# A change to a kernel

A Trainium2 kernel in raw Bass. Each change is traced through the code before it is run; then its result is given, and at the end why.

## The inputs

The reference program's inputs, by name, type and shape:

~~~text
x: float32 [50000, 256]
src: int32 [12500]
dst: int32 [12500]
L0_gnn_W: float32 [256, 8, 32]
L0_gnn_att_src: float32 [8, 32]
L0_gnn_att_dst: float32 [8, 32]
L0_gnn_bias: float32 [256]
L1_gnn_thetas: float32 [3, 256, 256]
L1_gnn_phis: float32 [3, 256, 256]
L1_gnn_gammas: float32 [3, 256]
L1_gnn_betas: float32 [3, 256]
~~~

## The kernel

This version passes the check below. Parts that the changes do not touch are left out, as marked.

~~~python
from contextlib import ExitStack
import struct
import concourse.bass as bass
from concourse import mybir
from concourse.alu_op_type import AluOpType as ALU
ACT = mybir.ActivationFunctionType
AX = mybir.AxisListType
F32 = mybir.dt.float32
I32 = mybir.dt.int32
P = 128
N = 50000
E = 12500
# ... lines 13 to 15 left out
L = 3
G = 4
SUP = G * P
NS = -(-E // SUP)
# ... lines 20 to 48 left out
def gnn(nc, x, src, dst, w, att_src, att_dst, bias, theta_t, phi_t, gammas, betas, out):
    ctx = ExitStack()
    with ctx:
# ... lines 52 to 65 left out
        agg_dram = [nc.dram_tensor(f"agg{l}", (EP, D), F32).ap() for l in range(L - 1)]
# ... lines 67 to 69 left out
        def part_of(lo, n, rows=P):
            assert lo + n <= ARENA
            return arena[0:rows, lo:lo + n]
        ident = sb("ident", [P, P])
# ... lines 74 to 82 left out
        gb = sb("gb", [P, 2, L, 2])
# ... lines 84 to 171 left out
        s_near_got = [sem(f"near_got_{b}") for b in range(3)]
# ... lines 173 to 177 left out
        s_far_got = [sem(f"far_got_{b}") for b in range(3)]
        s_far_done = sem("far_done")
        s_near_done = sem("near_done")
        s_conv_scan = sem("conv_scan")
# ... lines 182 to 267 left out
        RC = 3
        conv_in = part_of(0, 6144).rearrange("p (b a g f) -> p b a g f", b=RC, a=2, g=G)
# ... lines 270 to 274 left out
        thp = part_of(18432, 3072).rearrange("p (l a k f) -> p l a k f", l=L, a=2, k=2)
# ... lines 276 to 300 left out
        def in_steps(stages, count):
            for s in range(count + max(lag for lag, _ in stages)):
                for lag, f in stages:
                    if 0 <= s - lag < count:
                        f(s - lag)
# ... lines 306 to 331 left out
        def setup_pool(pl):
            pl.memset(sort_buf[0], PAD_KEY).then_inc(s_key_pad, 1)
            pl.memset(ident[:, :], 0.0).then_inc(s_const, 1)
            pl.memset(signs[:, :, :], 1.0).then_inc(s_const, 1)
            pl.wait_ge(s_const, 2)
            pl.affine_select(out=ident[:, :], in_=ident[:, :], compare_op=ALU.not_equal, fill=1.0, base=0,
# ... lines 338 to 494 left out
        def sort_pe(pe):
            pe.wait_ge(s_const, 3)
            pe.wait_ge(s_signs, SIGNS)
            for c, k in enumerate((0, 2, 3, 4, 5, 6, 7, 8)):
                pe.transpose(bank[7][:, c:c + 1], signs[0:1, k, :], ident[0:1, 0:1]).then_inc(s_sign_col, 1)
            for i, (n, cur) in enumerate(SORT_MARKS):
                pe.wait_ge(s_sort, n)
                for k in range(2):
                    pe.transpose(turned_keys[i % 2][:, k * P:(k + 1) * P], sort_buf[cur][:, k * P:(k + 1) * P], ident[:, :]).then_inc(s_sort_turned, 1)
# ... lines 504 to 532 left out
        def lists_pe(pe):
# ... lines 534 to 537 left out
            for k in range(2):
                pe.transpose(bank[0][:, k * P:(k + 1) * P], ext[:, k, 1:P + 1], ident[:, :]).then_inc(s_lists_turned, 1)
            for k in range(2):
                pe.transpose(bank[0][:, (2 + k) * P:(3 + k) * P], low_f[:, k, :], ident[:, :]).then_inc(s_lists_turned, 1)
            pe.wait_ge(s_lists, 1)
            for k in range(2):
                pe.transpose(bank[1][:, k * P:(k + 1) * P], end_id[:, k, :], ident[:, :]).then_inc(s_lists_turned, 1)
# ... lines 545 to 574 left out
        def first_pe(pe):
            pe.wait_ge(s_const, 3)
            pe.wait_ge(s_decoded, 8)
            pe.transpose(bank[4][0:1, 0:P], ext[:, 1, 1:2], ident[:, :]).then_inc(s_first_turned, 1)
# ... lines 579 to 609 left out
        def pre_load(a, use):
            g = group_at(use)
            rows, p, r = node_rows(g)
# ... lines 613 to 615 left out
            a.dma_start(pre[0:p, b, 0:r, :], x[rows, :].rearrange("(p r) f -> p r f", r=r)).then_inc(s_rows_in[b], 16)
# ... lines 617 to 623 left out
        def pre_store(a, g):
            rows, p, r = node_rows(g)
            stored = s_big_stored[g - PRE_SORT] if in_big(g) else s_rows_stored[ring_use(g) % PRE_RING]
            a.wait_ge(s_pre_normed, g + 1)
            a.dma_start(x1_dram[rows, :].rearrange("(p r) f -> p r f", r=r), pre_rows(g)[0:p, 0:r, :]).then_inc(stored, 16)
# ... lines 629 to 676 left out
        def pre_stats(v, g):
            rows, p, r = node_rows(g)
# ... lines 679 to 692 left out
        def pre_std(a, g):
            rows, p, r = node_rows(g)
# ... lines 695 to 698 left out
        def pre_finish(v, g):
            rows, p, r = node_rows(g)
            b, e = g % PRE_RING, g % 2
            near, off, d = recip_ps[0:p, 0:r], offset_ps[0:p, 0:r], step[0:p, 0:r]
# ... lines 703 to 705 left out
            v.reciprocal(near, std[0:p, e, 0:r]).then_inc(s_pre_newton, 1)
            v.wait_ge(s_pre_newton, newtons(g) + 1)
            v.scalar_tensor_tensor(d, mv[0:p, e, 0:r, 1], EPS, near, ALU.add, ALU.mult).then_inc(s_pre_newton, 1)
            v.scalar_tensor_tensor(off, mv[0:p, e, 0:r, 0], -1.0, near, ALU.mult, ALU.mult).then_inc(s_pre_newton, 1)
            v.wait_ge(s_pre_newton, newtons(g) + 2)
            v.scalar_tensor_tensor(d, d, -0.5, near, ALU.mult, ALU.mult).then_inc(s_pre_newton, 1)
            v.wait_ge(s_pre_newton, newtons(g) + 4)
            v.scalar_tensor_tensor(inv[0:p, b, 0:r], d, 1.5, near, ALU.add, ALU.mult).then_inc(s_pre_shift, 1)
            v.scalar_tensor_tensor(shift[0:p, b, 0:r], d, 1.5, off, ALU.add, ALU.mult).then_inc(s_pre_shift, 1)
        def pre_norm(a, g):
            rows, p, r = node_rows(g)
# ... lines 717 to 734 left out
        def gat_pe(pe):
            pe.wait_ge(s_weights, 8)
            pe.wait_ge(s_idx, 3)
            def turn(t):
                for n in range(4):
                    a, j = 1 - n // 2, n % 2
                    if j == 0:
                        pe.wait_ge((s_src_got, s_dst_got)[a][t % 2], 64 * (t // 2 + 1))
                    if t:
                        pe.wait_ge(s_row_kept, 4 * (t - 1) + n + 1)
                    for g in range(G):
                        m = pe.transpose(bank[n][:, g * P:(g + 1) * P], rows_in[:, t % 2, a, g, j * P:(j + 1) * P], ident[:, :])
                    m.then_inc(s_row_turned, 1)
            def products(t):
                par = t % 2
                pe.wait_ge(s_row_kept, 4 * t + 4)
                if t:
                    pe.wait_ge(s_score, t)
                else:
                    pe.wait_ge(s_first, 2)
                for n in range(4):
                    a, k = n // 2, n % 2
                    m = pe.matmul(bank[4][0:H, :], v_att[:, a, k, :], turned[:, par, a, k, :], start=(n == 0), stop=(n == 3))
                m.then_inc(s_logits, 1)
                for j in range(2):
                    if t:
                        pe.wait_ge(s_h_kept, 2 * t - 1 + j)
                    for k in range(2):
                        m = pe.matmul(bank[5 + j], w_sb[:, k, j * P:(j + 1) * P], turned[:, par, 0, k, :], start=(k == 0), stop=(k == 1))
                    m.then_inc(s_h_done, 1)
            in_steps([(0, turn), (1, products)], NS)
# ... lines 766 to 804 left out
        def soft_flags_pe(pe):
            pe.wait_ge(s_score, NS)
            pe.wait_ge(s_soft_flags, 5)
            for k in range(4):
                pe.transpose(bank[4][0:1, k * P:(k + 1) * P], soft_col[:, k:k + 1], ident[:, :]).then_inc(s_soft_rows, 1)
# ... lines 810 to 822 left out
        def soft_carry_pe(pe, at, rows_before, cols_before):
            pe.wait_ge(s_soft, at + 2)
            pe.transpose(bank[4][0:1, 0:P], fw[:, BQ - 1:BQ], ident[:, :]).then_inc(s_soft_rows, 1)
            pe.transpose(bank[4][0:1, P:2 * P], bw[:, 0:1], ident[:, :]).then_inc(s_soft_rows, 1)
            pe.wait_ge(s_soft, at + 4)
            pe.transpose(bank[4][:, 256:257], carry_row[:, 0, 0:P], ident[0:1, 0:1]).then_inc(s_soft_cols, 1)
            pe.transpose(bank[4][:, 257:258], carry_row[:, 1, 1:P + 1], ident[0:1, 0:1]).then_inc(s_soft_cols, 1)
# ... lines 830 to 892 left out
        def msg_dve(v):
# ... lines 894 to 909 left out
            def rows(t):
                q = t % 4
                v.wait_ge(s_num_turned, t + 1)
                if t > 3:
                    v.wait_ge(s_x1_squares, G * (t - 3))
                for n in range(G):
                    v.scalar_tensor_tensor(x1_big[:, t, n, :], bank[n // 2][:, (n % 2) * D:(n % 2 + 1) * D], 0.0, xd[:, t % MR, n, :],
                                           ALU.max, ALU.add, accum_out=sum1[:, q, n:n + 1]).then_inc(s_x1_sum, 1)
                v.wait_ge(s_x1_sum, G * (t + 1))
                v.tensor_scalar(mean1[:, q, :], sum1[:, q, :], -1.0 / (D * ROOT), None, ALU.mult).then_inc(s_x1_mean, 1)
            def finish(t):
# ... lines 921 to 924 left out
                near, off, d = recip1_ps[:, 0:n, :], offset1_ps[:, 0:n, :], step1[:, 0:n, :]
# ... lines 926 to 930 left out
                v.reciprocal(near, std1[:, part_k, :]).then_inc(s_x1_newton, 1)
                v.wait_ge(s_x1_newton, 4 * k + 1)
                v.scalar_tensor_tensor(d, var1[:, part_k, :], EPS, near, ALU.add, ALU.mult).then_inc(s_x1_newton, 1)
                v.scalar_tensor_tensor(off, mean1[:, part_k, :], float(ROOT), near, ALU.mult, ALU.mult).then_inc(s_x1_newton, 1)
                v.wait_ge(s_x1_newton, 4 * k + 2)
                v.scalar_tensor_tensor(d, d, -0.5, near, ALU.mult, ALU.mult).then_inc(s_x1_newton, 1)
                v.wait_ge(s_x1_newton, 4 * k + 4)
                v.scalar_tensor_tensor(inv1[:, part_k, :], d, 1.5, near, ALU.add, ALU.mult).then_inc(s_x1_shift, 1)
                v.scalar_tensor_tensor(shift1[:, part_k, :], d, 1.5, off, ALU.add, ALU.mult).then_inc(s_x1_shift, 1)
            in_steps([(0, sums), (2, finish), (1, rows)], NS)
        def msg_pe(pe):
# ... lines 942 to 951 left out
            def turn(t):
                par = t % 2
                pe.wait_ge(s_num, 2 * t + 2)
                if t:
                    pe.wait_ge(s_x1_sum, G * t)
                for g in range(G):
                    for j in range(2):
                        m = pe.transpose(bank[g // 2][:, (g % 2) * D + j * P:(g % 2) * D + (j + 1) * P],
                                         num[:, par, j, g * P:(g + 1) * P], ident[:, :])
                m.then_inc(s_num_turned, 1)
            in_steps([(0, alphas), (1, turn)], NS)
# ... lines 963 to 990 left out
            for t in range(NS):
                pl.wait_ge(s_x1_normed, t + 1)
                for g in range(G):
                    pl.indirect_dma_start(x1_dram[:, :], bass.IndirectOffsetOnAxis(ap=idx[:, D_END, t * G + g:t * G + g + 1], axis=0),
                                          x1_big[:, t, g, :], None, bounds_check=N - 1, oob_is_err=False).then_inc(s_x1_put, 16)
            pl.wait_ge(s_x1_put, 16 * NC)
        def theta_sync(sp):
            for l in range(L):
                sp.dma_start(thp[:, l, 0, :, :], theta_t[l].rearrange("(k p) n -> p k n", p=P)).then_inc(s_theta, 16)
                sp.dma_start(thp[:, l, 1, :, :], phi_t[l].rearrange("(k p) n -> p k n", p=P)).then_inc(s_theta, 16)
        def theta_dve(v):
            v.wait_ge(s_theta, 2 * L * 16)
            for l in range(L):
                v.tensor_tensor(thp[:, l, 1, :, :], thp[:, l, 1, :, :], thp[:, l, 0, :, :], ALU.subtract).then_inc(s_phi, 1)
        turn_bank = [bank[0], bank[1]]
        far_bank = [bank[2], bank[3]]
        near_bank = [bank[4], bank[5]]
        row_bank = [bank[6], bank[7]]
        def half(j, t):
            return h_big[:, t, j, :]
        def turns_before(l, t):
            return 4 * t if l == 0 else 4 * NS + 2 * NS * (l - 1) + 2 * t
        def tiles_before(par, l, t):
            return l * (NS // 2 + 1 - par) + t // 2
        def ring_before(b, l, t):
            return l * len(range(b, NS, RC)) + t // RC
        def conv_sync(sp, l):
            def masks(t):
                if l == 0 and t == 0:
                    all_stored(sp)
                tl = l * NS + t
                if tl > 1:
                    sp.wait_ge(s_conv_ends, 2 * (tl - 1))
                for m, flat in ((mask, neg_dram), (mask_n, end_dram)):
                    sp.dma_start(m[:, tl % 2, :], flat[t % NS * SUP:(t % NS + 1) * SUP].partition_broadcast(P)).then_inc(s_conv_mask[tl % 2], 16)
            def store(t):
                sp.wait_ge(s_agg_kept, 2 * (l * NS + t) + 2)
                sp.dma_start(agg_dram[l][t * SUP:(t + 1) * SUP, :].rearrange("(g p) f -> p g f", p=P), agg_rows[:, t % 2, :, :]).then_inc(s_agg_stored[t % 2], 16)
            first = 2 if l else 0
            for s in range(first, NS + 3):
                if l < L - 1 and 0 <= s - 3:
                    store(s - 3)
                if s < (NS + 2 if l < L - 1 else NS):
                    masks(s)
            if l < L - 1:
                for par in range(2):
                    sp.wait_ge(s_agg_stored[par], 16 * tiles_before(par, l + 1, 0))
                sp.sem_inc(s_agg_ready, 1)
            if l == 0:
                for b in range(RC):
                    sp.wait_ge(s_x1s_stored[b], 16 * len(range(b, NS, RC)))
                sp.sem_inc(s_x1s_ready, 1)
        def first_pool(pl):
            for t in range(NS):
                b = t % RC
                if t >= RC:
                    pl.wait_ge(s_x1s_stored[b], 16 * (t // RC))
                    pl.wait_ge(s_conv_turned, turns_before(0, t - RC + 1))
                for a, k, got in ((1, S_DST, s_far_got), (0, S_SRC, s_near_got)):
                    for g in range(G):
                        pl.indirect_dma_start(conv_in[:, b, a, g, :], None, x1_dram[:, :],
                                              bass.IndirectOffsetOnAxis(ap=idx[:, k, t * G + g:t * G + g + 1], axis=0)).then_inc(got[b], 16)
        def later_pool(pl, l):
            pl.wait_ge(s_agg_ready, l)
            if l == 1:
                pl.wait_ge(s_x1s_ready, 1)
                pl.wait_ge(s_slot_got, 16 * G * SLOTS_EARLY)
            for t in range(NS):
                b = t % RC
                if l == 1:
                    for k in range(2):
                        if t == SLOTS_EARLY + k * SLOTS_STEPS:
                            pl.wait_ge(s_slot_late[k], 16 * G * SLOTS_STEPS)
                    for c in range(3 * t + min(t, 2), min(3 * t + min(t, 1) + 4, G * (NS - SLOTS_EARLY))):
                        slot_lookup(pl, SLOTS_EARLY * G + c, s_slot_late[c // (G * SLOTS_STEPS)])
                pl.wait_ge(s_conv_turned, turns_before(l, max(t - RC + 1, 0)))
                for g in range(G):
                    pl.indirect_dma_start(conv_in[:, b, 1, g, :], None, agg_dram[l - 1][:, :],
                                          bass.IndirectOffsetOnAxis(ap=slot[:, t * G + g:t * G + g + 1], axis=0)).then_inc(s_far_got[b], 16)
        def conv_pe(pe, l):
# ... lines 1071 to 1083 stand in the diff
                    for g in range(G):
                        m = pe.transpose(turn_bank[j][:, g * P:(g + 1) * P], conv_in[:, b, a, g, j * P:(j + 1) * P], ident[:, :])
                    m.then_inc(s_conv_turned, 1)
            def far(t):
                tl, par = l * NS + t, t % 2
                for j in range(2):
                    pe.wait_ge(s_conv_kept, turns_before(l, t) + 2)
                    if tl:
                        pe.wait_ge(s_conv_scan, 2 * tl - 1 + j)
                    for k in range(2):
                        m = pe.matmul(far_bank[j], thp[:, l, 0, k, j * P:(j + 1) * P], far_t[:, par, k, :], start=(k == 0), stop=(k == 1))
                    m.then_inc(s_far_done, 1)
            def near(t):
                tl, par = l * NS + t, t % 2
                for j in range(2):
                    if l == 0:
                        pe.wait_ge(s_conv_kept, turns_before(l, t) + 4)
                    else:
                        pe.wait_ge(s_near_kept, 2 * (tl - NS) + 2)
                    if tl:
                        pe.wait_ge(s_conv_ends, 2 * tl - 1 + j)
# ... lines 1105 to 1114 stand in the diff
                for b in range(2):
                    if tl:
                        pe.wait_ge(s_agg_kept, 2 * tl - 1 + b)
                    for g in range(2 * b, 2 * b + 2):
# ... lines 1119 to 1127 stand in the diff
            def keep(t):
                tl, par = l * NS + t, t % 2
                if t > 1:
                    a.wait_ge(s_far_done, 2 * tl - 2)
                    a.wait_ge(s_near_done, 2 * tl - 2)
                if l == 0:
                    for n in range(4):
                        a.wait_ge(s_conv_turned, 4 * t + n + 1)
                        kept = (far_t, near_t)[n // 2]
                        a.activation(kept[:, par, n % 2, :], turn_bank[n % 2], ACT.Copy).then_inc(s_conv_kept, 1)
                        if n == 2:
                            b = t % RC
                            a.wait_ge(s_near_got[b], 64 * (t // RC + 1))
                            a.dma_start(x1s_dram[t * SUP:(t + 1) * SUP, :].rearrange("(g p) f -> p g f", p=P), conv_in[:, b, 0, :, :]).then_inc(s_x1s_stored[b], 16)
                else:
                    for j in range(2):
                        a.activation(near_t[:, par, j, :], half(j, t), ACT.Relu, scale=bn_scale[:, j:j + 1], bias=bn_shift[:, j:j + 1]).then_inc(s_near_kept, 1)
                    for j in range(2):
                        a.wait_ge(s_conv_turned, turns_before(l, t) + j + 1)
                        a.activation(far_t[:, par, j, :], turn_bank[j], ACT.Relu, scale=bn_scale[:, j:j + 1], bias=bn_shift[:, j:j + 1]).then_inc(s_conv_kept, 1)
            def squares(t):
                tl = l * NS + t
                for j in range(2):
                    a.wait_ge(s_conv_ends, 2 * tl + j + 1)
                    if tl or j:
                        a.wait_ge(s_conv_squared, 2 * tl + j)
                    a.activation(sq, half(j, t), ACT.Square, accum_out=part[:, 1, j, t:t + 1]).then_inc(s_conv_squared, 1)
            def keep_rows(t):
                tl, par = l * NS + t, t % 2
                if tl > 1:
                    a.wait_ge(s_agg_stored[par], 16 * tiles_before(par, l, t))
                for b in range(2):
                    a.wait_ge(s_agg_turned, 2 * tl + b + 1)
                    a.activation(agg_rows[:, par, 2 * b:2 * b + 2, :].rearrange("p g f -> p (g f)"), row_bank[b], ACT.Copy).then_inc(s_agg_kept, 1)
            in_steps([(0, keep)] + ([(3, keep_rows)] if l < L - 1 else []) + [(2, squares)], NS)
        def conv_dve(v, l):
            for t in range(NS):
                tl, par = l * NS + t, t % 2
                v.wait_ge(s_conv_mask[tl % 2], 32 * (tl // 2 + 1))
                for j in range(2):
                    v.wait_ge(s_far_done, 2 * tl + j + 1)
                    initial = runmax[:, 1 - par, j, SUP - 1:SUP] if t else 0.0
                    v.tensor_tensor_scan(runmax[:, par, j, :], mask[:, tl % 2, :], far_bank[j], initial, ALU.add, ALU.max).then_inc(s_conv_scan, 1)
                for j in range(2):
                    v.wait_ge(s_conv_scan, 2 * tl + j + 1)
                    v.wait_ge(s_near_done, 2 * tl + j + 1)
                    v.tensor_tensor(near_bank[j], runmax[:, par, j, :], near_bank[j], ALU.add).then_inc(s_conv_summed, 1)
                for j in range(2):
                    v.wait_ge(s_conv_summed, 2 * tl + j + 1)
                    v.scalar_tensor_tensor(half(j, t), near_bank[j], 0.0, mask_n[:, tl % 2, :], ALU.max, ALU.mult,
                                           accum_out=part[:, 0, j, t:t + 1]).then_inc(s_conv_ends, 1)
                v.wait_ge(s_conv_ends, 2 * tl + 2)
        BN_STEPS = 12
        def norm_dve(v, l):
            v.wait_ge(s_conv_squared, 2 * NS * (l + 1))
            n = BN_STEPS * l
            def s(ins):
                nonlocal n
                n += 1
                ins.then_inc(s_bn_steps, 1)
                v.wait_ge(s_bn_steps, n)
            s(v.tensor_reduce(tot[:, :, :], part[:, :, :, :], AX.X, ALU.add))
            s(v.tensor_scalar(bn[:, 0:2, :], tot[:, :, :], 1.0 / N, None, ALU.mult))
            s(v.tensor_tensor(bn[:, 2, :], bn[:, 0, :], bn[:, 0, :], ALU.mult))
            s(v.tensor_tensor(bn[:, 2, :], bn[:, 1, :], bn[:, 2, :], ALU.subtract))
            v.sem_inc(s_bn_var, 1)
            v.wait_ge(s_bn_std, l + 1)
            s(v.reciprocal(bn[:, 3, :], bn[:, 3, :]))
            s(v.scalar_tensor_tensor(bn[:, 4, :], bn[:, 3, :], -0.5, bn[:, 3, :], ALU.mult, ALU.mult))
            s(v.tensor_scalar(bn[:, 2, :], bn[:, 2, :], EPS, None, ALU.add))
            s(v.tensor_tensor(bn[:, 4, :], bn[:, 2, :], bn[:, 4, :], ALU.mult))
            s(v.scalar_tensor_tensor(bn[:, 3, :], bn[:, 4, :], 1.5, bn[:, 3, :], ALU.add, ALU.mult))
            s(v.tensor_tensor(bn_scale[:, :], bn[:, 3, :], gb[:, 0, l, :], ALU.mult))
            s(v.tensor_tensor(bn[:, 2, :], bn[:, 0, :], bn_scale[:, :], ALU.mult))
            s(v.tensor_tensor(bn_shift[:, :], gb[:, 1, l, :], bn[:, 2, :], ALU.subtract))
            v.sem_inc(s_bn_ready, 1)
        def norm_act(a, l):
            a.wait_ge(s_bn_var, l + 1)
            a.activation(bn[:, 3, :], bn[:, 2, :], ACT.Sqrt, bias=eps_b[:, :]).then_inc(s_bn_std, 1)
        def last_state_dve(v):
# ... lines 1208 to 1223 left out
        def last_state_pe(pe):
            for j in range(2):
                pe.wait_ge(s_c_steps, 2 + j)
                pe.matmul(bank[6][:, j * P:(j + 1) * P], cmat[:, :], ident[:, :], start=True, stop=True).then_inc(s_c_turned, 1)
        def final_sync(sp):
            sp.wait_ge(s_conv_squared, 2 * NS * L)
# ... lines 1230 to 1233 left out
        def final_act(a):
            a.wait_ge(s_bn_ready, L)
# ... lines 1236 to 1240 left out
        def final_pe(pe):
# ... lines 1242 to 1249 left out
            def turn(t):
                par = t % 2
                pe.wait_ge(s_state_c, 2 * t + 2)
                if t > 1:
                    pe.wait_ge(s_fin_sum, t - 1)
                for g in range(G):
                    for k in range(2):
                        m = pe.transpose(bank[2 * par + g // 2][:, (g % 2) * D + k * P:(g % 2) * D + (k + 1) * P],
                                         fin_t[:, t % FT, k, g * P:(g + 1) * P], ident[:, :])
                m.then_inc(s_fin_turned, 1)
            in_steps([(0, mean), (2, turn)], NS)
        def final_dve(v):
# ... lines 1262 to 1273 left out
            in_steps([(0, less_means), (3, sums)], NS)
        def final_pool(pl):
# ... lines 1276 to 1284 left out
            in_steps([(0, put), (1, landed)], NS)
        def ring_uses(b, count=PG + 1):
            return (len(range(b, RING_USES, PRE_RING)) if b < PRE_RING else 0) + len(range(b, count, DENSE_RING))
        def dense_sync(sp):
            def load(g):
                rows, p, r = node_rows(g)
# ... lines 1291 to 1296 left out
                sp.dma_start(y_tile[0:p, b, 0:r, :], x1_dram[rows, :].rearrange("(p r) f -> p r f", r=r)).then_inc(s_rows_in[b], 16)
            def store(g):
                rows, p, r = node_rows(g)
                b = g % DENSE_RING
                sp.wait_ge(s_dense_normed, g + 1)
                sp.dma_start(out[rows, :].rearrange("(p r) f -> p r f", r=r), y_tile[0:p, b, 0:r, :]).then_inc(s_rows_stored[b], 16)
            in_steps([(DENSE_RING - 1, store), (0, load)], PG + 1)
            for b in range(DENSE_RING):
                sp.wait_ge(s_rows_stored[b], 16 * ring_uses(b))
        def dense_dve(v):
            def add(g):
                rows, p, r = node_rows(g)
# ... lines 1309 to 1312 left out
            def normed(g):
                rows, p, r = node_rows(g)
# ... lines 1315 to 1326 left out
            in_steps([(0, add), (2, normed)], PG + 1)
        def dense_act(a):
            for g in range(PG + 1):
                rows, p, r = node_rows(g)
# ... lines 1331 to 1345 left out
        def _(sp):
# ... lines 1347 to 1358 left out
            in_steps([(0, lambda t: msg_load(sp, t))], NS)
            for l in range(L):
# ... lines 1361 to 1364 left out
        def _(pool):
# ... lines 1366 to 1370 left out
            for l in range(1, L):
# ... lines 1372 to 1374 left out
        def _(act):
# ... lines 1376 to 1406 left out
            for l in range(L):
# ... lines 1408 to 1412 left out
        def _(dve):
# ... lines 1414 to 1450 left out
            for l in range(L):
# ... lines 1452 to 1457 left out
        def _(pe):
# ... lines 1459 to 1466 left out
            for l in range(L):
# ... lines 1468 to 1470 left out
def layout(x, src, dst, L0_gnn_W, L0_gnn_att_src, L0_gnn_att_dst, L0_gnn_bias,
           L1_gnn_thetas, L1_gnn_phis, L1_gnn_gammas, L1_gnn_betas):
    import numpy as np
    by_feature = lambda a: np.ascontiguousarray(np.asarray(a).reshape(L, 2, P).transpose(2, 0, 1))
# ... lines 1475 to 1495 left out
~~~

## The check

Each version is built for the chip and then run in the instruction-level simulator with its race detector on. The run must end, and the outputs must be finite and agree with the reference within bounds. A version can fail by a data race, a semaphore race, a deadlock, NaN or inf, wrong values, a read of memory that it has not written, or a refusal by the build. The simulator fills memory that was never written with NaN and refuses most reads of bytes that still belong to an earlier tile. The race detector takes semaphore waits and drains, with what follows from them, as order. Queue order serves between TensorE's matmuls and transposes, except in the row-tile case below; on another engine it does not order a compute instruction's write after an earlier compute instruction's read, whatever the distance. It also counts as data races, when nothing orders them, two engines on one PSUM bank and 32-partition quadrant, reads included; two matmuls from different row tiles of one tiling mode into one bank and quadrant; and two Pool instructions in which different Q7 cores both read or both write the same 16 partitions, the cores being counted from each operand's start partition. A wait on an engine's compute instruction covers its earlier compute instructions. Most reads of SBUF or PSUM bytes last written under another tensor's name are refused, padding included.

## Change 1, to the kernel above

~~~diff
--- before.py
+++ after.py
@@ -1071,13 +1071,14 @@
             if l == 0:
                 pe.wait_ge(s_phi, L)
                 pe.wait_ge(s_x1_sum, G * NS)
-            def turn(t):
+            def turn(t, near_rows):
                 b = t % RC
-                pe.wait_ge(s_far_got[b], 64 * (ring_before(b, l, t) + 1))
-                for n in range(4 if l == 0 else 2):
+                if near_rows:
+                    pe.wait_ge(s_near_got[b], 64 * (t // RC + 1))
+                else:
+                    pe.wait_ge(s_far_got[b], 64 * (ring_before(b, l, t) + 1))
+                for n in (2, 3) if near_rows else (0, 1):
                     a, j = 1 - n // 2, n % 2
-                    if n == 2:
-                        pe.wait_ge(s_near_got[b], 64 * (t // RC + 1))
                     use = turns_before(l, t) + n
                     if use > 1:
                         pe.wait_ge(s_conv_kept, use - 1)
@@ -1105,10 +1106,10 @@
                     for k in range(2):
                         m = pe.matmul(near_bank[j], thp[:, l, 1, k, j * P:(j + 1) * P], near_t[:, par, k, :], start=(k == 0), stop=(k == 1))
                     m.then_inc(s_near_done, 1)
-            def products(t):
-                far(t)
-                if l == 0 or t:
-                    near(t)
+            def keep_clock(count):
+                pe.wait_ge(s_conv_scan, 2 * NS * l)
+                for _ in range(count):
+                    pe.matmul(far_bank[0], ident[:, :], thp[:, l, 0, :, :].rearrange("p k f -> p (k f)"), start=True, stop=True)
             def rows(t):
                 tl = l * NS + t
                 pe.wait_ge(s_conv_ends, 2 * tl + 2)
@@ -1119,9 +1120,35 @@
                         for k in range(2):
                             m = pe.transpose(row_bank[b][:, (g % 2) * D + k * P:(g % 2) * D + (k + 1) * P], half(k, t)[:, g * P:(g + 1) * P], ident[:, :])
                     m.then_inc(s_agg_turned, 1)
-            if l:
-                near(0)
-            in_steps([(0, turn), (1, products)] + ([(2, rows)] if l < L - 1 else []), NS)
+            if l == 0:
+                for t in range(NS):
+                    turn(t, False)
+                    if t > 0:
+                        near(t - 1)
+                    if t > 1:
+                        rows(t - 2)
+                    turn(t, True)
+                    far(t)
+                near(NS - 1)
+                rows(NS - 2)
+                rows(NS - 1)
+                return
+            keep_clock(4)
+            near(0)
+            keep_clock(5)
+            turn(0, False)
+            far(0)
+            turn(1, False)
+            far(1)
+            near(1)
+            for s in range(2, NS + 2):
+                if s < NS:
+                    turn(s, False)
+                if 2 < s <= NS:
+                    far(s - 1)
+                    near(s - 1)
+                if l < L - 1:
+                    rows(s - 2)
         def conv_act(a, l):
             if l:
                 a.wait_ge(s_bn_ready, l)
~~~

### Trace

1. The diff in order.
 - Hunk 1: `turn` takes `near_rows` and does n = 0, 1 (far rows, `s_far_got`) or n = 2, 3 (near rows, `s_near_got`). It touches `turn_bank` (banks 0, 1), `conv_in`, `s_conv_kept` and `s_conv_turned`.
 - Hunk 2: `products` goes. `keep_clock(count)` arrives: matmuls into `far_bank[0]` (bank 2) from `ident` and `thp[:, l, 0]`, after a wait on `s_conv_scan`, with no increment.
 - Hunk 3: the `in_steps` call on TensorE gives way to explicit loops, one for layer 0 and one for later layers. They reorder `turn`, `far`, `near` and `rows`.

 Constants: NS = ceil(12500/512) = 25, RC = 3, G = 4, L = 3.

2. Hunk 1, numbering. In layer 0, `turn(t, False)` gives increments 4t+1 and 4t+2 of `s_conv_turned`, and `turn(t, True)` gives 4t+3 and 4t+4. The ScalarE side waits `a.wait_ge(s_conv_turned, 4 * t + n + 1)` for n = 0..3, so the numbers still agree.
 Bank reuse: `use = turns_before(l, t) + n` with `pe.wait_ge(s_conv_kept, use - 1)`. For t = 3, n = 2, use = 14 waits for 13, which is the copy of use 12 out of `turn_bank[0]`. The previous content has been read, so this closes.
 The DMA waits: `s_near_got[b]` ≥ 64·(t//3+1) stands before n = 2, as it did. For later layers `near_rows` is always False, and n = 0, 1 equals the old `range(2)`.

3. Hunk 2, legality of `keep_clock`. The stationary operand is `ident`, 128×128. The moving operand is `thp[:, l, 0, :, :]` flattened to 2·256 = 512 columns, contiguous because k and f are the innermost dims of `thp`. The output is one bank of 512 fp32, which the Trainium skill's PSUM page gives as the limit of one matmul.
 Who wrote `thp[:, l, 0]`? `theta_sync` did, and `pe.wait_ge(s_phi, L)` in layer 0 follows the DVE wait for all theta loads.
 Could bank 2 still be read by VectorE? `pe.wait_ge(s_conv_scan, 2 * NS * l)` is 50 at l = 1, which is every scan of layer 0, and scans are the readers of `far_bank`. The scratch sums are then replaced by `far(0)` with `start=(k == 0)`. TensorE writes land in issue order, as the PSUM page states. No fault here.

4. Hunk 3, layer 0, the first trips on TensorE:
 - t = 0: turn(0,F), turn(0,T), far(0).
 - t = 1: turn(1,F), near(0), turn(1,T), far(1).
 - t = 2: turn(2,F), near(1), rows(0), turn(2,T), far(2).
 - t = 3: turn(3,F), near(2), rows(1), turn(3,T), far(3).

 ScalarE runs `in_steps([(0, keep)] + [(3, keep_rows)] + [(2, squares)], NS)`; within one s, the stages run in list order:
 - s = 0: keep(0).
 - s = 1: keep(1).
 - s = 2: keep(2), squares(0).
 - s = 3: keep(3), keep_rows(0), squares(1).

5. Trips 0 to 2. far(0) waits `s_conv_kept` ≥ 2, from keep(0). near(0) waits for 4, also keep(0), which needs `s_conv_turned` 4 from turn(0,T): issued. far(1) waits `s_conv_scan` ≥ 1 and then 2, given by VectorE's t = 0 scans from far(0).
 near(1) waits `s_conv_kept` ≥ 8 and `s_conv_ends` ≥ 1, 2: VectorE t = 0 needs only far(0), near(0) and mask 0.
 rows(0) has tl = 0, so the `if tl:` wait on `s_agg_kept` is skipped; it waits `s_conv_ends` ≥ 2, already met. keep(2) waits `s_far_done` ≥ 2 and `s_near_done` ≥ 2, met by far(0) and near(0), and `s_conv_turned` up to 12, which turn(2,T) gives after rows(0).
 The mask supply: sync's masks(0) to masks(2) come before any `store`, since `store(s - 3)` first appears at s = 3; masks(2) needs `s_conv_ends` ≥ 2. These trips go through.

6. Trip 3. turn(3,F) waits `s_conv_kept` ≥ 11 and 12, from keep(2): met, and it brings `s_conv_turned` to 14. near(2) waits `s_conv_kept` ≥ 12 and `s_conv_ends` ≥ 3, 4: VectorE t = 1 has far(1), near(1) and mask 1, so it passes.
 Then rows(1): tl = 1, `s_conv_ends` ≥ 4 passes. Next, `pe.wait_ge(s_agg_kept, 2 * tl - 1 + b)` at b = 0 asks for 1. Who brings `s_agg_kept` to 1? Among the printed lines only `keep_rows`, whose `.then_inc(s_agg_kept, 1)` follows the copy out of `row_bank[b]`. That is keep_rows(0), in ScalarE step s = 3 after keep(3).

7. Can keep(3) finish? It first needs `s_far_done` ≥ 4 and `s_near_done` ≥ 4: far(1) and near(1), done. n = 0 waits for 13 and n = 1 for 14: met by turn(3,F). n = 2 waits `s_conv_turned` ≥ 4·3+2+1 = 15. Increment 15 is the first of turn(3,T), which TensorE issues after rows(1).
 So TensorE stands in rows(1) on keep_rows(0); ScalarE stands in keep(3) on turn(3,T). Each is behind the other in an in-order instruction stream.

8. Could the cycle be broken? rows(1) could only pass if `s_agg_kept` were already 1, but ScalarE's earlier steps hold no keep_rows. TensorE's reordering, as the Trainium skill's tensor engine page has it, pulls only LDWEIGHTS ahead; the MATMULs stay in program order, so turn(3,T) cannot overtake.
 VectorE and the DMA queues signal neither semaphore. In the former order, `turn(3)` ran all four n before `rows(1)` in the same step, so keep(3) finished and keep_rows(0) followed. Splitting `turn` and putting `rows(t - 2)` between its halves creates the cycle. The off-by-one reading also fails: rows(t−2) needs 2t−5 and 2t−4, which is keep_rows(t−3), and that always lies behind keep(t).

9. Remaining places, briefly. Is any race met before trip 3? far(t) now runs a step earlier: its bank is guarded by `s_conv_scan` ≥ 2tl−1+j, and `far_t[:, par]` is not rewritten until keep(t+2) has waited `s_far_done` ≥ 2t+2. near(t−1) keeps its `s_conv_ends` guard on `near_bank`. The row banks are first written by rows(0), and their copy-out is what rows(1) waits for. None of these accesses is unordered.
 In the later layers, turn(s,False) covers the whole turn of a step and stands before rows(s−2), so that loop has no split. It is not reached.

10. Weighing. The build-side operands look legal and no race is met in trips 0 to 2. The cycle at t = 3 of layer 0 depends on no timing: `s_agg_kept` ≥ 1 on TensorE against `s_conv_turned` ≥ 15 on ScalarE. The forecast is a hang in the first convolution layer, on every schedule.

Verdict before the run: it deadlocks (chance of passing: 2 in 100).

### Result

The version deadlocked.

~~~text
DeadlockException: Deadlock detected!
simulate(): machine quiescent with 22 timeline(s) still parked — deadlock:
  Core 0: ACT waits for PE, PE waits for ACT.
  Core 0: ACT is stuck at I-6164 (Activation, kernel.py:1164): conv_turned (Sem213) is 14 and must be >= 15. PE I-14055 (Matmult, kernel.py:1086) would add 1, but comes 12 instructions after I-14041, where PE is stuck; 185 more instructions would a
~~~

## Trying a fix

Steps 6 and 7 found it: ACT's `conv_turned` 14 against 15 is keep(3) awaiting turn(3, True), behind rows(1) on PE. The message is cut after "185 more instructions would a". The repair must issue the near turn before `rows(t - 2)`; later layers have no split.

~~~diff
--- before.py
+++ after.py
@@ -1126,7 +1126,7 @@
                     if t > 0:
                         near(t - 1)
+                    turn(t, True)
                     if t > 1:
                         rows(t - 2)
-                    turn(t, True)
                     far(t)
                 near(NS - 1)
~~~

At t = 3, turn(3, True) needs only `s_conv_kept` 13 and 14, from keep(3)'s first two copies. keep(3) then finishes, keep_rows(0) brings `s_agg_kept` to 2, and rows(1) passes before far(3). The counts and bank guards are unchanged, and the tail still has keep_rows(t - 3) free of later turns. The remaining risk is a fault in `keep_clock` or the later-layer loop, which the hang hid; their printed waits close, so a pass is likely. Chance of passing: 88 in 100.

The patched version passed the check.

The run confirms that the cycle is gone and that `keep_clock` and the later layers pass too, though no run tested those hunks alone; the patched version was not run on a chip. The patch cures the fault. It gives up only `rows(t - 2)` between the halves of a turn. The forecast's "needs only `s_conv_kept` 13 and 14" is false: `turn(3, True)` also waits for `s_near_got[0]` at 128. Its "must" is too strong: `keep_rows(t - 3)` put ahead of `keep(t)` on ScalarE would break the same cycle (not run).

## Why change 1 failed

The deciding rule comes from the code: two in-order instruction streams must not each wait for an increment that the other issues only after its own blocked wait. Before the change, one `turn(t)` issued all four increments ahead of `rows`, which kept ScalarE's `keep(t)` from waiting behind it. The tensor engine page lets TensorE pull only LDWEIGHTS ahead, so a chip would hang as well (not run).

The trace in hindsight. The forecast was right, and by the real cause. Steps 6 and 7 decided it, and both hold; step 8's general form holds as well, since it makes the cycle independent of the particular trip. Step 9's "The row banks are first written by rows(0)" is true of the convolution only: the printed `gat_pe` writes bank 6 and `sort_pe` writes bank 7 earlier.

The message confirms PE and ACT as the pair. It does not name the semaphore on which PE stands, so the choice of `s_agg_kept` rests on printed code.

The pass of the patched version bears out steps 3 and 9 on `keep_clock`, the earlier `far` and the later-layer loop as far as the check goes.

To carry over. When a change puts a wait ahead of an increment in one instruction stream, as here between the halves of a split stage, check whether the signal for that wait first needs that increment, directly or through other engines.
